# A change to a kernel

A Trainium2 kernel in raw Bass. Each change is traced through the code before it is run; then its result is given, and at the end why.

## The inputs

From the reference program:

~~~python
kernel_name = 'mk_metaformer_d2_conv_nchw256_r2_dd0124'
~~~

The reference program's inputs, by name, type and shape:

~~~text
x: float32 [4, 128, 32, 32]
L0_conv_offset_w: float32 [27, 128, 3, 3]
L0_conv_offset_b: float32 [27]
L0_conv_dcn_w: float32 [128, 128, 3, 3]
L0_ffn_attention_mask: float32 [8, 1, 1, 2048]
L0_ffn_wr: float32 [128, 1]
L0_ffn_br: float32 [1]
L0_ffn_w1: float32 [128, 512]
L0_ffn_b1: float32 [512]
L0_ffn_w2: float32 [512, 128]
L0_ffn_b2: float32 [128]
L1_conv_weight: float32 [128, 128, 3, 3]
L1_ffn_W_gat: float32 [128, 16]
L1_ffn_att_src: float32 [4, 4]
L1_ffn_att_dst: float32 [4, 4]
L1_ffn_b_gat: float32 [16]
L1_ffn_ln_gamma: float32 [16]
L1_ffn_ln_beta: float32 [16]
L1_ffn_W1: float32 [4, 128, 256]
L1_ffn_b1: float32 [4, 256]
L1_ffn_W2: float32 [4, 256, 128]
L1_ffn_b2: float32 [4, 128]
L1_ffn_edge_index: int32 [2, 524288]
~~~

## The kernel

This version passes the check below. Parts that the changes do not touch are left out, as marked.

~~~python
from collections import namedtuple
from contextlib import ExitStack
import numpy as np
import concourse.bass as bass
from concourse import mybir
F32 = mybir.dt.float32
BF16 = mybir.dt.bfloat16
I32 = mybir.dt.int32
ALU = mybir.AluOpType
ACT = mybir.ActivationFunctionType
AX_X = mybir.AxisListType.X
P = 128
IMGS = 4
SIDE = 32
POS = SIDE * SIDE
NODES = IMGS * POS
CHUNK = 512
CHUNKS = NODES // CHUNK
TILES = NODES // P
TAPS = 9
HROWS = SIDE // 2
SRC_T = POS // P
PAD = SIDE + 2
GROUP = 4
WIN = 8
LEAD = 3
OWN_ROWS = SIDE + 2 * LEAD
FAR = 1.9 * 1.9
RING = 3
FILLS = 2 * TAPS + 3
BLOCK_A = 4
X_AT = 3 * WIN * BLOCK_A
KEPT = POS // 2 - 1
HID = 4
EDGES = 524288
ECOLS = EDGES // P
FIRST = 32
KEPT1 = ECOLS // FIRST * 8
FRONT = 5
FRONT_N = ECOLS // FIRST * FRONT
BATCH = 96
BCHUNKS = 64
KEPT2 = BCHUNKS * 8
ROUND = 16
HALFR = ROUND // 2
KEPT_ROUNDS = 7
MAX_BATCHES = -(-ECOLS // BATCH)
MAX_ROUNDS = ECOLS * P // ROUND
LAST = NODES - 1
NONE = -8192.0
KEY_PART = 1024
KEY_STEPS = 10
SURE = 2.0 ** 27
KEY_BIAS = (-1.0, -LAST / 2, (LAST / 2 + 0.25) * SURE, (LAST - 0.5) * SURE)
BIG = 1e30
HEADS = 4
EXPERTS = 4
HE = HEADS * EXPERTS
ROW = HE + HEADS
HIS = TILES
PIECE = 16
PIECES = KEPT1 // PIECE // IMGS
LayerNorm = namedtuple("LayerNorm", "eps mean_ready centred squared var_ready std_ready inv_ready spread normed")
def metaformer_kernel(nc, a, out):
    with ExitStack() as ctx:
        def sb(name, shape, dt=F32):
            return ctx.enter_context(nc.sbuf_tensor(name, shape, dt))
        def sem(name):
            return ctx.enter_context(nc.semaphore(name))
        banks = ctx.enter_context(nc.psum_tensor("banks", [P, 8, CHUNK], F32))
        ps = [banks[:, i, :] for i in range(8)]
        bank_of = lambda i, p=slice(0, P): banks[p, bass.ds(i, 1), :].rearrange("p o c -> p (o c)")
        X = sb("X", [P, CHUNKS, CHUNK])
        T = sb("T", [P, CHUNKS, CHUNK])
        wide_buf = sb("wide_buf", [P, SRC_T * TAPS * P + 4 * GROUP * CHUNK])
        scratch = wide_buf[:, 0:SRC_T * TAPS * P]
        RW = scratch[:, 0:NODES].rearrange("p (i c) -> p i c", c=CHUNK)
        YF = scratch[:, NODES:2 * NODES].rearrange("p (i c) -> p i c", c=CHUNK)
        XP = sb("XP", [P, IMGS, PAD, PAD])
        sq = sb("sq", [P, 2, CHUNK])
        dev = sb("dev", [P, TILES])
        inv = sb("inv", [P, TILES])
        ident = sb("ident", [P, P])
        mean_w = sb("mean_w", [P, P])
        eps = sb("eps", [P, 2])
        k_bias = sb("k_bias", [P, 4])
        ones_b = sb("ones_b", [P, P], BF16)
        later = sb("later", [P, P])
        rows_g = sb("rows_g", [P, 2, HALFR, ROW])
        vals2 = sb("vals2", [P, 2, HALFR, ROW])
        w_off = rows_g[:, :, :, :].rearrange("p a k f -> p (a k f)")[:, 0:TAPS * 32].rearrange("p (k c) -> p k c", c=32)
        b_off = sb("b_off", [32, 1])
        taps_w = sb("taps_w", [P, 2 * TAPS * P])
        w_dcn = taps_w[:, 0:TAPS * P]
        shared = sb("shared", [P, 4096])
        split = lambda t: t.bitcast(BF16).rearrange("p (i c) -> p i c", c=CHUNK)
        HATS = [split(shared[:, 0:2048]), split(shared[:, 2048:4096])]
        sel = sb("sel", [P, 3 * TAPS, P], BF16)
        zero_b = sb("zero_b", [P, CHUNK], BF16)
        ident_b = sb("ident_b", [P, P], BF16)
        neg_x = sb("neg_x", [P, 1])
        neg_y = sb("neg_y", [P, SRC_T])
        y_win = sb("y_win", [P, WIN])
        x_own = sb("x_own", [P, TAPS])
        YT = scratch[:, :].rearrange("p (t k) -> p t k", t=SRC_T)
        ten_flat = wide_buf[:, SRC_T * TAPS * P:]
        TEN = ten_flat.rearrange("p (a b c) -> p a b c", a=4, b=GROUP)
# ... lines 108 to 114 left out
        YTN = ten_flat[:, 3072:3072 + RING * POS].rearrange("p (r t c) -> p r t c", r=RING, t=SRC_T)
        YTE = ten_flat[:, 6144:6144 + 9 * P].rearrange("p (k c) -> p k c", k=TAPS)
# ... lines 117 to 138 left out
        offs = scratch[:, 2 * ECOLS:2 * ECOLS + TILES * 32].rearrange("p (t k) -> p t k", k=32)
        off_rows = sq[0:32, :, :]
        def hat_space(t):
            hats, rest = (t[:, o:o + SRC_T * TAPS * WIN].rearrange("p (a r) -> p a r", r=WIN) for o in (0, 576))
            xs, x_rest = (t[:, o:o + SRC_T * TAPS].rearrange("p (t k) -> p t k", k=TAPS) for o in (1152, 1224))
            cols = [t[:, o:o + 1024].bitcast(BF16).rearrange("p (t k) -> p t k", k=2 * P) for o in (1296, 2320)]
            return hats, rest, xs, x_rest, cols
# ... lines 146 to 159 left out
        N_LEFT, N_A, N_B, N_BATCH, N_EA, N_EB, N_BASE, N_ALL, N_FAR, N_KEPT, N_REST = range(11)
# ... lines 161 to 171 left out
        rounds_d = nc.dram_tensor("rounds_d", (MAX_ROUNDS, P, ROUND), F32, kind="Internal").ap()
        generic_d = nc.dram_tensor("generic_d", (P, MAX_BATCHES * BATCH), F32, kind="Internal").ap()
        table_d = nc.dram_tensor("table_d", (NODES, ROW), F32, kind="Internal").ap()
# ... lines 175 to 204 left out
        score = sb("score", [P, HIS, EXPERTS])
        gate = sb("gate", [P, HIS, EXPERTS])
        pair = shared[:, 0:1024].rearrange("p (a t f) -> p a t f", a=2, t=HIS)
        mid = pads[:, 0:4 * CHUNK].rearrange("p (a b c) -> p a b c", a=2, b=2)
        y_exp = [scratch[:, 0:NODES], scratch[:, NODES:2 * NODES],
                 TEN[:, 0:2, :, :].rearrange("p a b c -> p (a b c)"), TEN[:, 2:4, :, :].rearrange("p a b c -> p (a b c)")]
        y_exp = [y.rearrange("p (i c) -> p i c", c=CHUNK) for y in y_exp]
        def image(t):
            return t[:, :, :].rearrange("p (n h) c -> p n (h c)", n=IMGS)
        x_in, wa_in, wb_in = sem("x_in"), sem("wa_in"), sem("wb_in")
        made = sem("made")
        padded = sem("padded")
        def layer_norm(tag, e):
            return LayerNorm(e, *(sem(f"{tag}_{n}") for n in LayerNorm._fields[1:]))
        ln0, ln1, ln2, ln3 = (layer_norm(f"ln{i}", e) for i, e in enumerate((0, 1, 0, 1)))
        off_ready, off_out, off_turned, offs_ready, prep_chain = (sem(f"off_{n}") for n in ("ready", "out", "turned", "offs", "chain"))
        hats_ready, rows_turned, rows_done, sel_made, far_sel, reps_made = (sem(n) for n in (
            "hats_ready", "rows_turned", "rows_done", "sel_made", "far_sel", "reps_made"))
        x_bc, y_bc, w_done, own_zero = (sem(n) for n in ("x_bc", "y_bc", "w_done", "own_zero"))
        bc_ready, ax_done, rx_done, txm_done = sem("bc_ready"), sem("ax_done"), sem("rx_done"), sem("txm_done")
        abs_done, relu_done, ten_done, main_done = sem("abs_done"), sem("relu_done"), sem("ten_done"), sem("main_done")
        own_ready = sem("own_ready")
        yt_ready, yt_done, res1 = sem("yt_ready"), sem("yt_done"), sem("res1")
        wrb_done = sem("wrb_done")
        rw_ready, rw_done, diag_done, col_done = sem("rw_ready"), sem("rw_done"), sem("diag_done"), sem("col_done")
        cmp_part, cmp_done, rank_ready, kept_done = sem("cmp_part"), sem("cmp_done"), sem("rank_ready"), sem("kept_done")
        h_ready, gelu_done, y_ready, yf_done = sem("h_ready"), sem("gelu_done"), sem("y_ready"), sem("yf_done")
        fin_a, fin_b, res2 = sem("fin_a"), sem("fin_b"), sem("res2")
# ... lines 233 to 239 left out
        batches_known, batch_ready, turned, turned_out, batch_known = (sem(n) for n in (
            "batches_known", "batch_ready", "turned", "turned_out", "batch_known"))
# ... lines 242 to 255 left out
        gates_known, gates_ready, gated, gated_b, res4 = (sem(n) for n in ("gates_known", "gates_ready", "gated", "gated_b", "res4"))
        def spread(engine, half, g):
            ks = slice(GROUP * g, GROUP * (g + 1))
            return engine.tensor_tensor(spread_v[g][half].rearrange("p k (t f) -> p k t f", f=ROW),
                                        oh[half][:, ks, :].unsqueeze(3).to_broadcast([P, GROUP, HIS, ROW]),
                                        vals2[:, half, ks, :].unsqueeze(2).to_broadcast([P, GROUP, HIS, ROW]), ALU.mult)
        def spread_pairs(engine, half, wait):
            spread(engine, half, 1).then_inc(pair_chain, 1)
            wait()
            t = spread_v[1][half]
            return engine.tensor_tensor(t[:, 0:GROUP // 2, :], t[:, 0:GROUP // 2, :], t[:, GROUP // 2:GROUP, :], ALU.add)
        def unit_fills(s):
            k, h = (s // 2 + 1) % TAPS, s % 2
            f = 2 * k + k // 3 + h + (1 if k % 3 else 0)
            yield f, (k, h)
            if h == 1 and k % 3 == 0:
                yield f + 1, (k, 2)
        tap_blocks = (slice(0, BLOCK_A), slice(BLOCK_A, TAPS))
        block_of = lambda k: 0 if k < BLOCK_A else 1
        def x_at(cols, p):
            return cols[:, :, X_AT:X_AT + 3 * TAPS].rearrange("p t (k s) -> p t k s", s=3)[:, :, :, p]
        def y_at(cols, taps, p):
            first = 0 if taps.start == 0 else P
            k = taps.stop - taps.start
            return cols[:, :, first:first + 3 * WIN * k].rearrange("p t (k s r) -> p t k s r", k=k, s=3)[:, :, :, p, :]
        block = ctx.enter_context(nc.Block())
        WA, WB_, WC = 16 * 7, 16 * 8, 16 * 8
# ... lines 283 to 354 left out
        def _(pool):
# ... lines 356 to 395 left out
            def select_rows(taps, at, width, step, first, signal, done):
                rows = sel[:, at:at + width, :].rearrange("p a b -> p (a b)").rearrange("p (k w c) -> p k w c", k=taps, w=WIN if step > 0 else 1)
                for s in range(3):
                    nc.gpsimd.affine_select(out=rows, in_=rows, compare_op=ALU.not_equal, fill=1.0, base=-first - WIN * s,
                                            pattern=[[-3 * WIN, taps], [-step, rows.shape[2]], [0, rows.shape[3]]],
                                            channel_multiplier=1).then_inc(signal, 1)
                    pool.wait_ge(signal, done + s + 1)
# ... lines 403 to 423 left out
            with pool.If(is_far > 0):
# ... lines 425 to 430 left out
                for n in range(IMGS):
                    pool.wait_ge(yt_done, 3 * SRC_T * n + 2)
                    nc.gpsimd.tensor_copy(own_img, image(T)[:, n, :]).then_inc(own_ready, 1)
            with pool.If(is_far < 1):
# ... lines 435 to 437 left out
                with pool.Fori(0, IMGS - 1) as n:
                    pool.wait_ge(yt_ready, FILLS * (n + 1))
                    pool.sem_inc(passed, 1)
                    nc.gpsimd.tensor_copy(own_img, image(T)[:, bass.ds(n + 1, 1), :].rearrange("p o c -> p (o c)")).then_inc(own_ready, 1)
# ... lines 442 to 446 left out
            for i in range(CHUNKS):
                pool.wait_ge(ln1.normed, i + 3)
                nc.gpsimd.tensor_tensor(X[:, i, :], X[:, i, :], T[:, i, :], ALU.add).then_inc(fin_b, 1)
            for n in range(IMGS):
                for h in range(2):
                    i = 2 * n + h
                    pool.wait_ge(ln2.normed, i + 3)
                    nc.gpsimd.tensor_copy(XP[:, n, 1 + HROWS * h:1 + HROWS * (h + 1), 1:1 + SIDE],
                                          T[:, i, :].rearrange("p (r c) -> p r c", c=SIDE)).then_inc(padded, 1)
# ... lines 456 to 464 left out
            def gather(r, idx_ready, used, landed, by_half):
                for half in range(2):
                    pool.wait_ge(idx_ready, 2 * r + half + 2 if by_half else r + 2)
                    pool.sem_inc(passed, 1)
                    pool.wait_ge(used, 2 * r + half + 1)
                    pool.sem_inc(passed, 1)
                    for k in range(HALFR):
                        c = half * HALFR + k
                        pool.indirect_dma_start(rows_g[:, half, k, :], None, table_d,
                                                bass.IndirectOffsetOnAxis(ap=g_idx[:, c:c + 1], axis=0)).then_inc(landed[half], 16)
# ... lines 475 to 491 left out
                pool.wait_ge(gated, EXPERTS * (i + 1) + 2)
                pool.sem_inc(passed, 1)
                for e in (0, 2):
                    nc.gpsimd.tensor_tensor(y_exp[e][:, bass.ds(i, 1), :], y_exp[e][:, bass.ds(i, 1), :],
                                            y_exp[e + 1][:, bass.ds(i, 1), :], ALU.add).then_inc(gated_b, 1)
                pool.wait_ge(gated_b, 3 * i + 2)
                pool.sem_inc(passed, 1)
                nc.gpsimd.tensor_tensor(y_exp[0][:, bass.ds(i, 1), :], y_exp[0][:, bass.ds(i, 1), :],
                                        y_exp[2][:, bass.ds(i, 1), :], ALU.add).then_inc(gated_b, 1)
        @block.scalar
        def _(act):
            def norm(ln, between=None):
                for i in range(CHUNKS):
                    act.wait_ge(ln.centred, i + 3)
                    act.wait_ge(ln.var_ready, i + 1)
                    nc.scalar.activation(sq[:, i % 2, :], T[:, i, :], ACT.Square).then_inc(ln.squared, 1)
                if between is not None:
                    between()
                act.wait_ge(ln.var_ready, CHUNKS + 2)
                nc.scalar.activation(dev[:, :], ps[2][:, 0:TILES], ACT.Sqrt, bias=eps[:, ln.eps:ln.eps + 1]).then_inc(ln.std_ready, 1)
            def key_tests(q):
                cols = bass.ts(q, KEY_PART)
                act.wait_ge(e_step, KEY_STEPS * q + 7)
                act.sem_inc(passed, 1)
                nc.scalar.activation(k_src, src_i[:, cols], ACT.Relu, scale=-float(NODES)).then_inc(k_front, 1)
                act.wait_ge(e_step, KEY_STEPS * q + 8)
                act.sem_inc(passed, 1)
                nc.scalar.activation(k_last, dst_i[:, cols], ACT.Identity, bias=k_bias[:, 0:1], scale=-1.0).then_inc(k_front, 1)
                act.wait_ge(e_step, KEY_STEPS * q + KEY_STEPS)
                act.sem_inc(passed, 1)
                nc.scalar.activation(k_node, dst_i[:, cols], ACT.Abs, bias=k_bias[:, 1:2]).then_inc(k_tests, 1)
                act.wait_ge(k_tests, 2 * q + 1)
                act.sem_inc(passed, 1)
                nc.scalar.activation(k_node, k_node, ACT.Identity, bias=k_bias[:, 2:3], scale=-SURE).then_inc(k_tests, 1)
                act.wait_ge(e_step, KEY_STEPS * (q + 1) + 4)
                act.sem_inc(passed, 1)
                nc.scalar.activation(k_gen, k_src, ACT.Identity, bias=k_bias[:, 3:4], scale=-SURE).then_inc(k_gens, 1)
            act.wait_ge(made, 11)
            norm(ln0, lambda: (act.wait_ge(edges_first, 32), act.sem_inc(passed, 1), key_tests(0)))
            act.wait_ge(edges_in, 32)
            with act.Fori(1, ECOLS // KEY_PART) as q:
# ... lines 533 to 535 left out
            def keep_offsets(n):
                for h in range(2):
                    act.wait_ge(off_ready, 2 * n + h + 1)
                    if n > 0:
                        act.wait_ge(off_turned, n)
                    nc.scalar.activation(off_rows[:, h, :], ps[h][0:32, :], ACT.Identity, bias=b_off[:, :]).then_inc(off_out, 1)
                act.wait_ge(off_turned, n + 1)
                turned_at = ps[2][:, 0:SRC_T * 32].rearrange("p (t k) -> p t k", k=32)
                nc.scalar.copy(offs[:, SRC_T * n:SRC_T * (n + 1), 0:2 * TAPS], turned_at[:, :, 0:2 * TAPS]).then_inc(offs_ready, 1)
                nc.scalar.activation(masks[:, SRC_T * n:SRC_T * (n + 1), :], turned_at[:, :, 2 * TAPS:3 * TAPS], ACT.Sigmoid).then_inc(offs_ready, 1)
            def keep_rows(n, m):
                for h in range(2):
                    for b in range(2):
                        act.wait_ge(rows_turned, 4 * m + 2 * h + b + 1)
                        nc.scalar.copy(HATS[b][:, 2 * n + h, :], ps[4 + 2 * h + b][:, :]).then_inc(rows_done, 1)
# ... lines 551 to 556 left out
            with act.If(is_far > 0):
# ... lines 558 to 561 left out
                with act.Fori(0, IMGS) as n:
                    with act.Fori(0, TAPS) as k:
                        for h in range(2):
                            u = (n * TAPS + k) * 2 + h
                            act.wait_ge(bc_ready, u + 1)
                            act.wait_ge(txm_done, u + 1)
                            nc.scalar.activation(absx[:, h, :], ps[2][:, :], ACT.Abs, bias=neg_x[:, :]).then_inc(ax_done, 1)
                            act.wait_ge(ax_done, u + 2)
                            nc.scalar.activation(absx[:, h, :], absx[:, h, :], ACT.Relu, bias=1.0, scale=-1.0).then_inc(rx_done, 1)
                            for g in range(2):
                                b, v = 2 * h + g, 2 * u + g
# ... lines 573 to 583 left out
                def near_hat(n, s):
                    u, h = n * (2 * TAPS) + s, s % 2
                    act.wait_ge(x_bc, u + 1)
                    act.wait_ge(w_done, u + 1)
                    nc.scalar.activation(hat_x[:, h, :], ps[2][:, :], ACT.Abs, bias=neg_x[:, :]).then_inc(ax_done, 1)
                    act.wait_ge(ax_done, u + 2)
                    nc.scalar.activation(hat_x[:, h, :], hat_x[:, h, :], ACT.Relu, bias=1.0, scale=-1.0).then_inc(rx_done, 1)
                def keep_fills(s, at, free=None):
                    for f, (k, h) in unit_fills(s):
                        e = (f - 3) % FILLS
                        act.wait_ge(yt_ready, at + e + 1)
                        if free is not None:
                            act.wait_ge(main_done, free)
                        tiles = ps[(3, 6)[f % 2]]
                        if h == 2:
                            tiles, out = tiles[:, 0:3 * P], YTE[:, k:k + 3, :]
                        else:
                            out = YTN[:, k % RING, 4 * h:4 * h + 4, :]
                        nc.scalar.copy(out, tiles.rearrange("p (t c) -> p t c", c=P)).then_inc(yt_done, 1)
# ... lines 603 to 615 left out
            with act.Fori(0, IMGS) as n:
                for h in range(2):
                    i = 2 * n + h
                    for c in range(HID):
                        act.wait_ge(h_ready, HID * i + c + 1)
                        nc.scalar.activation(hid[h][:, c, :], ps[4 + c % 2][:, :], ACT.Gelu_apprx_tanh,
                                             bias=f_b1[:, c:c + 1]).then_inc(gelu_done, 1)
                    act.wait_ge(y_ready, i + 1)
                    act.wait_ge(col_done, 1)
                    nc.scalar.activation(YF[:, i, :], ps[6 + h][:, :], ACT.Identity, bias=f_b2[:, :]).then_inc(yf_done, 1)
            norm(ln2)
            act.wait_ge(made2, 5)
            batches = act.value_load(num[0:1, N_BATCH:N_BATCH + 1], min_val=1, max_val=MAX_BATCHES)
            act.sem_inc(turned_out, 2)
            with act.Fori(0, batches) as b:
                act.wait_ge(batch_ready, b + 1)
                for q in range(BATCH // 4):
                    act.wait_ge(turned, b * (BATCH // 4) + q + 2)
                    nc.scalar.activation(routed[:, q * CHUNK:(q + 1) * CHUNK], ps[4 + q % 2][:, :], ACT.Relu,
                                         bias=neg_lo[:, :]).then_inc(turned_out, 1)
            norm(ln3)
            act.wait_ge(rounds_known, 1)
# ... lines 638 to 640 left out
            def hidden(i, e):
                v = EXPERTS * i + e
                act.wait_ge(my_ready, v + 1)
                for c in range(2):
                    act.wait_ge(mid_ready, 2 * v + c + 1)
                    nc.scalar.activation(mid[:, e % 2, c, :], ps[2 + c][:, :], ACT.Gelu, bias=m_b1[:, e, c:c + 1]).then_inc(mid_done, 1)
            def expert_out(i, e):
                v = EXPERTS * i + e
                act.wait_ge(my_ready, v + 3)
                nc.scalar.activation(y_exp[e][:, i, :], ps[4 + e % 2][:, :], ACT.Identity, bias=m_b2[:, e:e + 1]).then_inc(my_done, 1)
            with act.Fori(0, CHUNKS) as i:
                hidden(i, 0)
# ... lines 653 to 661 left out
            act.wait_ge(f_ask, 1)
            nc.scalar.activation(cand[:, :, :], cand[:, :, :], ACT.Exp).then_inc(f_exp, 1)
            act.wait_ge(f_ask, 2)
            nc.scalar.activation(s_max[:, :, :], s_max[:, :, :], ACT.Exp).then_inc(f_exp, 1)
            act.wait_ge(f_ask, 3)
            nc.scalar.activation(stat[:, 1, :], stat[:, 1, :], ACT.Sqrt, bias=eps[:, 1:2]).then_inc(f_exp, 1)
            act.wait_ge(f_ask, 4)
            nc.scalar.activation(gate[:, :, :], gate[:, :, :], ACT.Exp).then_inc(f_exp, 1)
        @block.vector
        def _(dve):
            def norm(ln, res, credit, between=(None, None)):
                dve.sem_inc(ln.centred, 2)
                with dve.Fori(0, IMGS) as n:
                    for h in range(2):
                        i = 2 * n + h
                        if res is not None:
                            dve.wait_ge(res, i + credit + 1)
                        dve.wait_ge(ln.mean_ready, i + 1)
                        nc.vector.tensor_tensor(T[:, i, :], X[:, i, :], ps[h][:, :], ALU.subtract).then_inc(ln.centred, 1)
                if between[0] is not None:
                    between[0]()
                dve.wait_ge(ln.std_ready, 1)
                nc.vector.reciprocal(inv[:, :], dev[:, :]).then_inc(ln.inv_ready, 1)
                if between[1] is not None:
                    between[1]()
                dve.sem_inc(ln.normed, 2)
                with dve.Fori(0, IMGS) as n:
                    for h in range(2):
                        i = 2 * n + h
                        dve.wait_ge(ln.spread, i + 1)
                        nc.vector.tensor_tensor(T[:, i, :], T[:, i, :], ps[6 + h][:, :], ALU.mult).then_inc(ln.normed, 1)
            def chained(s_, first=0, apart=False):
                n = [0]
                def run(ins):
                    n[0] += 1
                    ins.then_inc(s_, 1)
                    dve.wait_ge(s_, first + n[0])
                    if apart:
                        dve.sem_inc(passed, 1)
                return run, n
            def make_keys(q):
                cols = bass.ts(q, KEY_PART)
                run, n = chained(e_step, KEY_STEPS * q + KEY_STEPS)
# ... lines 705 to 718 left out
            def first_keys():
                dve.wait_ge(edges_first, 32)
                make_keys(0)
            def second_keys():
                dve.wait_ge(edges_in, 32)
                make_keys(1)
# ... lines 725 to 741 left out
            def hats(n):
                hat, rest, xs, x_rest, cols = near_space
                cols = cols[n % 2]
                dve.wait_ge(offs_ready, 2 * n + 2)
                if n >= 2:
                    dve.wait_ge(rows_turned, 4 * (n - 1))
# ... lines 748 to 858 left out
            def weights(n, k, h):
                u = (n * TAPS + k) * 2 + h
                dve.wait_ge(rx_done, u + 1)
                dve.wait_ge(ten_done, 2 * u + 2)
                nc.vector.tensor_tensor(txm[:, h, :], absx[:, h, :], ps[3][:, :], ALU.mult).then_inc(txm_done, 1)
                dve.wait_ge(txm_done, u + 3)
                for g in range(2):
                    b, v = 2 * h + g, 2 * u + g
                    dve.wait_ge(relu_done, v + 1)
                    nc.vector.tensor_tensor(TEN[:, b, :, :], TEN[:, b, :, :],
                                            txm[:, h:h + 1, :].to_broadcast([P, GROUP, CHUNK]), ALU.mult).then_inc(ten_done, 1)
            def one_hot(n, k, h):
                u = PIECES * n + 2 * k + h
                dve.wait_ge(piece_added, u + 1)
                cols = bass.ds(u * PIECE, PIECE)
                nc.vector.tensor_tensor(oh_lo[:, h, :, :], lo_b[:, cols].unsqueeze(1).to_broadcast([P, P, PIECE]),
                                        lane_rep, ALU.is_equal)
                nc.vector.tensor_tensor(oh_hi[:, h, :, :], hi_b[:, cols].unsqueeze(1).to_broadcast([P, HIS, PIECE]),
                                        lane_rep[:, 0:HIS, :], ALU.is_equal).then_inc(piece_made, 1)
            def image_sums(n):
                dve.wait_ge(piece_added, PIECES * (n + 1) + 2)
                nc.vector.tensor_tensor(to_last[:, :], to_last[:, :], ps[7][:, 0:HIS], ALU.add).then_inc(shares_added, 1)
                for h in range(2):
                    i = 2 * n + h
                    nc.vector.tensor_tensor(X[:, i, :], X[:, i, :], ps[4 + h][:, :], ALU.add).then_inc(res1, 1)
# ... lines 884 to 935 left out
                def near_unit(n, s):
                    u, h = n * (2 * TAPS) + s, s % 2
                    dve.wait_ge(rx_done, u + 1)
                    dve.wait_ge(y_bc, u + 1)
                    dve.wait_ge(main_done, u + 1)
                    nc.vector.tensor_tensor(near_w[s % RING], banks[:, 0:2, :],
                                            hat_x[:, h:h + 1, :].to_broadcast([P, 2, CHUNK]), ALU.mult).then_inc(w_done, 1)
                    if s < PIECES:
                        one_hot(n, s // 2, h)
                    if s == 0:
                        with dve.If(n > 0):
                            last_sums(nc.s_assert_within(n - 1, 0, IMGS - 2, skip_runtime_bounds_check_because="n is above 0 here"))
                def last_sums(n):
                    dve.wait_ge(main_done, 2 * TAPS * (n + 1) + RING)
                    dve.sem_inc(passed, 1)
                    image_sums(n)
# ... lines 952 to 1006 left out
            BATCH_STEPS = 22
# ... lines 1008 to 1104 left out
            def decode(step, idx_ready, part=slice(0, ROUND)):
                step(nc.vector.tensor_scalar(g_int[:, part], round_k[:, part], -1.0, None, ALU.add))
                step(nc.vector.tensor_scalar(g_idx[:, part], g_int[:, part], LAST, None, ALU.bitwise_and))
                step(nc.vector.tensor_scalar(g_int[:, part], g_int[:, part], 12, None, ALU.arith_shift_right))
                step(nc.vector.tensor_copy(g_hi[:, part], g_int[:, part]))
                dve.sem_inc(idx_ready, 1)
# ... lines 1111 to 1118 left out
            def pick(step, half, first, out):
                k4 = out.shape[2]
                grid = sel_p[:, 2048 - HALFR * k4 * HIS:2048].rearrange("p (k f t) -> p k f t", k=HALFR, f=k4)
                step(nc.vector.tensor_tensor(grid, oh[half][:, :, :].unsqueeze(2).to_broadcast([P, HALFR, k4, HIS]),
                                             per_hi[:, first:first + k4, :].unsqueeze(1).to_broadcast([P, HALFR, k4, HIS]), ALU.mult))
                step(nc.vector.tensor_reduce(out, grid, AX_X, ALU.add))
            def one_hot_hi(half, hs):
                return nc.vector.tensor_tensor(oh[half][:, :, :], hs.unsqueeze(2).to_broadcast([P, HALFR, HIS]),
                                               lanes.unsqueeze(1).to_broadcast([P, HALFR, HIS]), ALU.is_equal)
            def kept_at(r, half):
                return kept_rows[:, bass.ds(r * (ROUND * ROW) + half * (HALFR * ROW), HALFR * ROW)].rearrange("p (k f) -> p k f", f=ROW)
# ... lines 1130 to 1296 left out
            dve.sem_inc(gates_known, 1)
            dve.wait_ge(my_done, 2 + CHUNKS * EXPERTS)
            dve.sem_inc(gated, 2)
            def gate_outputs(i):
                for e in range(EXPERTS):
                    v = EXPERTS * i + e
                    dve.wait_ge(gates_ready, v + 1)
                    nc.vector.tensor_tensor(y_exp[e][:, i, :], y_exp[e][:, i, :], ps[6 + e % 2][:, :], ALU.mult).then_inc(gated, 1)
            def add_outputs(i):
                dve.wait_ge(gated_b, 3 * i + 3)
                nc.vector.tensor_tensor(X[:, i, :], X[:, i, :], y_exp[0][:, i, :], ALU.add).then_inc(res4, 1)
            gate_outputs(0)
            with dve.Fori(1, CHUNKS) as i:
                gate_outputs(i)
                add_outputs(i - 1)
            add_outputs(CHUNKS - 1)
        @block.tensor
        def _(pe):
            def mm(o, l, r, start, stop, **kw):
                return nc.tensor.matmul(o, l, r, start=start, stop=stop, **kw)
            def norm(ln, res, credit):
                pe.sem_inc(ln.var_ready, 2)
                for i in range(CHUNKS + 2):
                    if i < CHUNKS:
                        if res is not None:
                            pe.wait_ge(res, i + credit + 1)
                        pe.wait_ge(ln.centred, i + 1)
                        mm(ps[i % 2][:, :], mean_w[:, :], X[:, i, :], True, True).then_inc(ln.mean_ready, 1)
                    if i >= 2:
                        pe.wait_ge(ln.squared, i - 1)
                        for j in range(CHUNK // P):
                            t = (i - 2) * (CHUNK // P) + j
                            last = mm(ps[2][:, t:t + 1], sq[:, i % 2, j * P:(j + 1) * P], mean_w[:, 0:1], True, True)
                        last.then_inc(ln.var_ready, 1)
                pe.wait_ge(ln.inv_ready, 1)
                for i in range(CHUNKS):
                    pe.wait_ge(ln.normed, i + 1)
                    for j in range(CHUNK // P):
                        t = i * (CHUNK // P) + j
                        last = mm(ps[6 + i % 2][:, j * P:(j + 1) * P], inv[:, t:t + 1].to_broadcast([P, P]), ident[:, :], True, True)
                    last.then_inc(ln.spread, 1)
            pe.wait_ge(x_in, 16 * IMGS)
            pe.wait_ge(made, 11)
            norm(ln0, None, 0)
            pe.wait_ge(wa_in, WA)
            pe.wait_ge(padded, CHUNKS)
            pe.wait_ge(made, 17)
            def conv(w, m, done):
                with pe.Fori(0, IMGS) as n:
                    for h in range(2):
                        for k in range(TAPS):
                            dy, dx = divmod(k, 3)
                            last = mm(bank_of(2 * n + h, slice(0, m)), w[:, k, :],
                                      XP[:, n, HROWS * h + dy:HROWS * h + dy + HROWS, dx:dx + SIDE], k == 0, k == TAPS - 1)
                        last.then_inc(done, 1)
            for n in range(IMGS):
                for h in range(2):
                    if n > 0:
                        pe.wait_ge(off_out, 2 * n + h - 1)
                    for k in range(TAPS):
                        dy, dx = divmod(k, 3)
                        last = mm(ps[h][0:32, :], w_off[:, k, :],
                                  XP[:, n, HROWS * h + dy:HROWS * h + dy + HROWS, dx:dx + SIDE], k == 0, k == TAPS - 1)
                    last.then_inc(off_ready, 1)
                if n > 0:
                    pe.wait_ge(offs_ready, 2 * n)
                for h in range(2):
                    pe.wait_ge(off_out, 2 * n + h + 1)
                    for j in range(4):
                        last = nc.tensor.transpose(ps[2][:, (4 * h + j) * 32:(4 * h + j + 1) * 32],
                                                   off_rows[:, h, j * P:(j + 1) * P], ident[0:32, 0:32])
                last.then_inc(off_turned, 1)
            def turn_rows(m, cols):
                pe.wait_ge(hats_ready, m + 1 if m < IMGS else m + 2)
                for h in range(2):
                    for b in range(2):
                        if m > 0:
                            pe.wait_ge(rows_done, 4 * (m - 1) + 2 * h + b + 1)
                        for j in range(4):
                            last = mm(ps[4 + 2 * h + b][:, j * P:(j + 1) * P], cols[:, 4 * h + j, b * P:(b + 1) * P], ident_b[:, :], True, True)
                        last.then_inc(rows_turned, 1)
            for n in range(IMGS):
                turn_rows(n, near_space[4][n % 2])
            def broadcast(n, k, h):
                u = (n * TAPS + k) * 2 + h
                pe.wait_ge(abs_done, 2 * u + 2)
                mm(ps[h][:, :], sel[:, k, :], HATS[block_of(k)][:, 2 * n + h, :], True, True)
                pe.wait_ge(ax_done, u + 1)
                mm(ps[2][:, :], sel[:, 2 * TAPS + k, :], HATS[0][:, 2 * n + h, :], True, True)
                pe.wait_ge(txm_done, u + 2)
                mm(ps[3][:, :], sel[:, TAPS + k, :], HATS[block_of(k)][:, 2 * n + h, :], True, True).then_inc(bc_ready, 1)
            def sample(n, k, h):
                u = (n * TAPS + k) * 2 + h
                for g in range(2):
                    v = 2 * u + g
                    pe.wait_ge(ten_done, v + 5)
                    for j in range(GROUP):
                        last = mm(ps[4 + h][:, :], YT[:, GROUP * g + j, k * P:(k + 1) * P], TEN[:, 2 * h + g, j, :], False, False,
                                  skip_group_check=True)
                    last.then_inc(main_done, 1)
# ... lines 1397 to 1410 left out
            def add_piece(n, k, h):
                pe.wait_ge(piece_made, PIECES * n + 2 * k + h + 1)
                for c in range(PIECE):
                    last = mm(ps[7][:, 0:HIS], oh_lo[:, h, :, c], oh_hi[:, h, :, c], k + h + c == 0,
                              2 * k + h == PIECES - 1 and c == PIECE - 1)
                last.then_inc(piece_added, 1)
            is_far = pe.value_load(num[0:1, N_FAR:N_FAR + 1], min_val=0, max_val=1)
            with pe.If(is_far > 0):
# ... lines 1419 to 1423 left out
                with pe.Fori(0, IMGS) as n:
# ... lines 1425 to 1430 left out
                    for q in range(3 * SRC_T):
# ... lines 1432 to 1434 left out
                        mm(ps[6 + q % 2][:, 0:w], own_img[:, t * P:(t + 1) * P], w_dcn[:, g * CHUNK:g * CHUNK + w],
                           True, True).then_inc(yt_ready, 1)
                    pe.wait_ge(yt_done, 3 * SRC_T * (n + 1) + 2)
                    for k in range(TAPS):
                        broadcast(n, k, 1)
# ... lines 1440 to 1448 left out
            def near_broadcast(n, s):
                u, (k, h) = n * (2 * TAPS) + s, divmod(s, 2)
                pe.wait_ge(ax_done, u + 1)
                mm(ps[2][:, :], sel[:, 2 * TAPS + k, :], HATS[0][:, 2 * n + h, :], True, True).then_inc(x_bc, 1)
                pe.wait_ge(w_done, u + 2)
                for v in range(2):
                    last = mm(ps[1 - v][:, :], sel[:, 2 * k + v, :], HATS[block_of(k)][:, 2 * n + h, :], True, True)
                last.then_inc(y_bc, 1)
            def own_tile(k, t):
                first = (4 * t + k // 3) * SIDE
                return own_rows[:, first:first + P]
            def make_fills(s, at):
                for f, (k, h) in unit_fills(s):
                    e = (f - 3) % FILLS
                    if not isinstance(at, int) or at + e >= 2:
                        pe.wait_ge(yt_done, at + e - (1 if f else 0))
                    bank = ps[(3, 6)[f % 2]]
                    if h == 2:
                        last = mm(bank[:, 0:3 * P], own_tile(k, SRC_T), w_dcn[:, k * P:(k + 3) * P], True, True)
                    else:
                        for j in range(4):
                            last = mm(bank[:, j * P:(j + 1) * P], own_tile(k, 4 * h + j), w_dcn[:, k * P:(k + 1) * P], True, True)
                    last.then_inc(yt_ready, 1)
            def near_sample(n, s):
                u, (k, h) = n * (2 * TAPS) + s, divmod(s, 2)
                pe.wait_ge(yt_done, FILLS * n + 2 * k + k // 3 + (1 if k % 3 else 0) + 2 + (1 if h and k % 3 == 0 else 0))
                pe.wait_ge(w_done, u + 3)
                w = near_w[s % RING].rearrange("p v (j c) -> p (v j) c", c=P)
                for j in range(5):
                    t = 4 * h + j
                    tile = YTN[:, k % RING, t, :] if t < SRC_T else YTE[:, k, :]
                    blocks = [b for b in (j - 1, 4 + j) if 0 <= b - 4 * (b == 4 + j) < 4]
                    a, z = blocks[0], blocks[-1]
                    last = mm(ps[4 + h][:, max(j - 1, 0) * P:min(j + 1, 4) * P], tile,
                              w[:, a:z + 1:max(z - a, 1), :], False, False, skip_group_check=True)
                last.then_inc(main_done, 1)
            with pe.If(is_far < 1):
# ... lines 1486 to 1489 left out
                with pe.Fori(0, IMGS) as n:
                    near_broadcast(n, 0)
                    for s in range(2 * TAPS):
                        if s + 1 < 2 * TAPS:
                            near_broadcast(n, s + 1)
                        if s == 0:
                            pe.wait_ge(res1, 2 * n + 2)
                            for b in range(2):
                                mm(ps[4 + b][:, :], zero_b[:, 0:P], zero_b[:, :], True, False, skip_group_check=True)
                        if s == 1:
                            pe.wait_ge(shares_added, n + 1)
                        if s == 2 * TAPS - 2:
                            pe.wait_ge(own_ready, n + 2)
                        make_fills(s, FILLS * n + 3)
                        if 0 < s <= PIECES:
                            add_piece(n, *divmod(s - 1, 2))
                        near_sample(n, s)
                pe.nop()
            norm(ln1, res1, 2)
            pe.wait_ge(wrb_done, 1)
            with pe.Fori(0, IMGS) as n:
                for h in range(2):
                    i = 2 * n + h
                    pe.wait_ge(ln1.normed, i + 3)
                    pe.wait_ge(rw_done, i + 1)
                    mm(ps[h][:, :], wr_b[:, :], T[:, i, :], True, True).then_inc(rw_ready, 1)
            with pe.Fori(0, IMGS) as n:
                for h in range(2):
                    i = 2 * n + h
                    for c in range(HID):
                        pe.wait_ge(gelu_done, HID * i + c + 1)
# ... lines 1521 to 1536 left out
            with pe.Fori(0, batches) as b:
                pe.wait_ge(batch_in, b * 16 + 16)
                for q in range(BATCH // 4):
                    pe.wait_ge(turned_out, b * (BATCH // 4) + q + 1)
                    for j in range(4):
                        last = nc.tensor.transpose(ps[4 + q % 2][:, j * P:(j + 1) * P],
                                                   batch_k[:, 4 * q + j:4 * q + j + 1].to_broadcast([P, P]), ident[:, :])
                    last.then_inc(turned, 1)
            pe.wait_ge(turned_out, batches * (BATCH // 4) + 2)
            pe.sem_inc(passed, 1)
            pe.wait_ge(padded, 2 * CHUNKS)
            conv(w_conv, P, cv_ready)
            pe.wait_ge(rounds_known, 1)
            pe.wait_ge(res3, 2 + 3)
            norm(ln3, res3, 2)
            pe.wait_ge(wc_in, WC)
            pe.wait_ge(ln3.normed, 2 + CHUNKS)
            for t in range(TILES):
                i, j = divmod(t, CHUNK // P)
                last = mm(ps[0][:, t * HE:(t + 1) * HE], T[:, i, j * P:(j + 1) * P], w_gat[:, :], True, True)
            last.then_inc(feat_ready, 1)
            def hidden(i, e):
                v = EXPERTS * i + e
                for c in range(2):
                    pe.wait_ge(mid_done, 2 * v + c + 1)
                    mm(ps[2 + c][:, :], m_w1[:, e, c * P:(c + 1) * P], T[:, i, :], True, True).then_inc(mid_ready, 1)
            def expert_out(i, e):
                v = EXPERTS * i + e
                pe.wait_ge(mid_done, 2 * v + 4)
                pe.wait_ge(my_done, v + 1)
                for c in range(2):
                    last = mm(ps[4 + e % 2][:, :], m_w2[:, e, c, :], mid[:, e % 2, c, :], c == 0, c == 1)
                last.then_inc(my_ready, 1)
# ... lines 1570 to 1602 left out
_WEIGHTS = {
# ... lines 1604 to 1613 left out
def kernel(**inputs):
# ... lines 1615 to 1635 left out
    a = {k: nc.dram_tensor(f"in_{k}", v.shape, mybir.dt.from_np(v.dtype), kind="ExternalInput").ap()
         for k, v in arrays.items()}
    out = nc.dram_tensor("out_x", (IMGS, P, SIDE, SIDE), F32, kind="ExternalOutput").ap()
# ... lines 1639 to 1642 left out
~~~

## The check

Each version is built for the chip and then run in the instruction-level simulator with its race detector on. The run must end, and the outputs must be finite and agree with the reference within bounds. A version can fail by a data race, a semaphore race, a deadlock, NaN or inf, wrong values, a read of memory that it has not written, or a refusal by the build. The simulator fills memory that was never written with NaN and refuses most reads of bytes that still belong to an earlier tile.

## Change 1, to the kernel above

~~~diff
--- before.py
+++ after.py
@@ -60,7 +60,7 @@
 HIS = TILES
 PIECE = 16
 PIECES = KEPT1 // PIECE // IMGS
-LayerNorm = namedtuple("LayerNorm", "eps mean_ready centred squared var_ready std_ready inv_ready spread normed")
+LayerNorm = namedtuple("LayerNorm", "eps turns mean_ready centred squared var_ready std_ready inv_ready spread normed")
 def metaformer_kernel(nc, a, out):
     with ExitStack() as ctx:
         def sb(name, shape, dt=F32):
@@ -78,7 +78,10 @@
         YF = scratch[:, NODES:2 * NODES].rearrange("p (i c) -> p i c", c=CHUNK)
         XP = sb("XP", [P, IMGS, PAD, PAD])
         sq = sb("sq", [P, 2, CHUNK])
-        dev = sb("dev", [P, TILES])
+        shared_buf = sb("shared", [P, 4096])
+        warm = sb("warm", [P, 2])
+        squares = shared_buf[:, 0:3072].rearrange("p (i c) -> p i c", c=CHUNK)
+        stds = shared_buf[:, 3072:4096].rearrange("p (g c) -> p g c", g=2)
         inv = sb("inv", [P, TILES])
         ident = sb("ident", [P, P])
         mean_w = sb("mean_w", [P, P])
@@ -92,7 +95,7 @@
         b_off = sb("b_off", [32, 1])
         taps_w = sb("taps_w", [P, 2 * TAPS * P])
         w_dcn = taps_w[:, 0:TAPS * P]
-        shared = sb("shared", [P, 4096])
+        shared = shared_buf
         split = lambda t: t.bitcast(BF16).rearrange("p (i c) -> p i c", c=CHUNK)
         HATS = [split(shared[:, 0:2048]), split(shared[:, 2048:4096])]
         sel = sb("sel", [P, 3 * TAPS, P], BF16)
@@ -214,10 +217,11 @@
         x_in, wa_in, wb_in = sem("x_in"), sem("wa_in"), sem("wb_in")
         made = sem("made")
         padded = sem("padded")
-        def layer_norm(tag, e):
-            return LayerNorm(e, *(sem(f"{tag}_{n}") for n in LayerNorm._fields[1:]))
-        ln0, ln1, ln2, ln3 = (layer_norm(f"ln{i}", e) for i, e in enumerate((0, 1, 0, 1)))
-        off_ready, off_out, off_turned, offs_ready, prep_chain = (sem(f"off_{n}") for n in ("ready", "out", "turned", "offs", "chain"))
+        turned_stds = sem("turned_stds")
+        def layer_norm(tag, e, turns):
+            return LayerNorm(e, turns, *(sem(f"{tag}_{n}") for n in LayerNorm._fields[2:]))
+        ln0, ln1, ln2, ln3 = (layer_norm(f"ln{i}", e, 2 * i) for i, e in enumerate((0, 1, 0, 1)))
+        off_ready, off_out, off_turned, offs_ready = (sem(f"off_{n}") for n in ("ready", "out", "turned", "offs"))
         hats_ready, rows_turned, rows_done, sel_made, far_sel, reps_made = (sem(n) for n in (
             "hats_ready", "rows_turned", "rows_done", "sel_made", "far_sel", "reps_made"))
         x_bc, y_bc, w_done, own_zero = (sem(n) for n in ("x_bc", "y_bc", "w_done", "own_zero"))
@@ -501,14 +505,23 @@
         @block.scalar
         def _(act):
             def norm(ln, between=None):
-                for i in range(CHUNKS):
+                nc.scalar.activation(warm[:, 0:1], eps[:, ln.eps:ln.eps + 1], ACT.Sqrt)
+                def square(i):
                     act.wait_ge(ln.centred, i + 3)
-                    act.wait_ge(ln.var_ready, i + 1)
-                    nc.scalar.activation(sq[:, i % 2, :], T[:, i, :], ACT.Square).then_inc(ln.squared, 1)
+                    if i >= 6:
+                        act.wait_ge(ln.var_ready, 1)
+                    nc.scalar.activation(squares[:, i % 6, :], T[:, i, :], ACT.Square).then_inc(ln.squared, 1)
+                def deviation(g):
+                    act.wait_ge(ln.var_ready, g + 1)
+                    nc.scalar.activation(stds[:, g, :], ps[4 + g][:, :], ACT.Sqrt, bias=eps[:, ln.eps:ln.eps + 1]).then_inc(ln.std_ready, 1)
+                for i in range(6):
+                    square(i)
+                deviation(0)
+                for i in range(6, CHUNKS):
+                    square(i)
                 if between is not None:
                     between()
-                act.wait_ge(ln.var_ready, CHUNKS + 2)
-                nc.scalar.activation(dev[:, :], ps[2][:, 0:TILES], ACT.Sqrt, bias=eps[:, ln.eps:ln.eps + 1]).then_inc(ln.std_ready, 1)
+                deviation(1)
             def key_tests(q):
                 cols = bass.ts(q, KEY_PART)
                 act.wait_ge(e_step, KEY_STEPS * q + 7)
@@ -671,25 +684,23 @@
         def _(dve):
             def norm(ln, res, credit, between=(None, None)):
                 dve.sem_inc(ln.centred, 2)
-                with dve.Fori(0, IMGS) as n:
-                    for h in range(2):
-                        i = 2 * n + h
-                        if res is not None:
-                            dve.wait_ge(res, i + credit + 1)
-                        dve.wait_ge(ln.mean_ready, i + 1)
-                        nc.vector.tensor_tensor(T[:, i, :], X[:, i, :], ps[h][:, :], ALU.subtract).then_inc(ln.centred, 1)
+                for i in range(CHUNKS):
+                    if res is not None:
+                        dve.wait_ge(res, i + credit + 1)
+                    dve.wait_ge(ln.mean_ready, i + 1)
+                    nc.vector.tensor_tensor(T[:, i, :], X[:, i, :], ps[i % 2][:, :], ALU.subtract).then_inc(ln.centred, 1)
                 if between[0] is not None:
                     between[0]()
-                dve.wait_ge(ln.std_ready, 1)
-                nc.vector.reciprocal(inv[:, :], dev[:, :]).then_inc(ln.inv_ready, 1)
-                if between[1] is not None:
-                    between[1]()
                 dve.sem_inc(ln.normed, 2)
-                with dve.Fori(0, IMGS) as n:
-                    for h in range(2):
-                        i = 2 * n + h
+                for g in range(2):
+                    dve.wait_ge(turned_stds, ln.turns + g + 1)
+                    nc.vector.reciprocal(inv[:, 16 * g:16 * (g + 1)].rearrange("p (c j) -> p j c", c=4),
+                                         ps[3][:, :].rearrange("p (j c r) -> p j c r", j=4, c=4)[:, :, :, 0]).then_inc(ln.inv_ready, 1)
+                    if g == 0 and between[1] is not None:
+                        between[1]()
+                    for i in range(4 * g, 4 * (g + 1)):
                         dve.wait_ge(ln.spread, i + 1)
-                        nc.vector.tensor_tensor(T[:, i, :], T[:, i, :], ps[6 + h][:, :], ALU.mult).then_inc(ln.normed, 1)
+                        nc.vector.tensor_tensor(T[:, i, :], T[:, i, :], ps[6 + i % 2][:, :], ALU.mult).then_inc(ln.normed, 1)
             def chained(s_, first=0, apart=False):
                 n = [0]
                 def run(ins):
@@ -1315,26 +1326,45 @@
             def mm(o, l, r, start, stop, **kw):
                 return nc.tensor.matmul(o, l, r, start=start, stop=stop, **kw)
             def norm(ln, res, credit):
-                pe.sem_inc(ln.var_ready, 2)
-                for i in range(CHUNKS + 2):
-                    if i < CHUNKS:
-                        if res is not None:
-                            pe.wait_ge(res, i + credit + 1)
+                def mean(i):
+                    if res is not None:
+                        pe.wait_ge(res, i + credit + 1)
+                    if i >= 2:
                         pe.wait_ge(ln.centred, i + 1)
-                        mm(ps[i % 2][:, :], mean_w[:, :], X[:, i, :], True, True).then_inc(ln.mean_ready, 1)
-                    if i >= 2:
-                        pe.wait_ge(ln.squared, i - 1)
-                        for j in range(CHUNK // P):
-                            t = (i - 2) * (CHUNK // P) + j
-                            last = mm(ps[2][:, t:t + 1], sq[:, i % 2, j * P:(j + 1) * P], mean_w[:, 0:1], True, True)
-                        last.then_inc(ln.var_ready, 1)
-                pe.wait_ge(ln.inv_ready, 1)
-                for i in range(CHUNKS):
+                    mm(ps[i % 2][:, :], mean_w[:, :], X[:, i, :], True, True).then_inc(ln.mean_ready, 1)
+                def variance(g):
+                    pe.wait_ge(ln.squared, 4 * g + 4)
+                    for c in range(4):
+                        last = mm(ps[4 + g][32 * c:32 * (c + 1), :], mean_w[:, 0:32], squares[:, (4 * g + c) % 6, :], True, True)
+                    last.then_inc(ln.var_ready, 1)
+                def turn(g):
+                    pe.wait_ge(ln.std_ready, g + 1)
+                    if g > 0:
+                        pe.wait_ge(ln.inv_ready, g)
+                    for j in range(4):
+                        last = nc.tensor.transpose(ps[3][:, j * P:(j + 1) * P], stds[:, g, j * P:(j + 1) * P], ident[:, :])
+                    last.then_inc(turned_stds, 1)
+                def spread(i):
+                    pe.wait_ge(ln.inv_ready, i // 4 + 1)
                     pe.wait_ge(ln.normed, i + 1)
                     for j in range(CHUNK // P):
                         t = i * (CHUNK // P) + j
-                        last = mm(ps[6 + i % 2][:, j * P:(j + 1) * P], inv[:, t:t + 1].to_broadcast([P, P]), ident[:, :], True, True)
+                        last = nc.tensor.transpose(ps[6 + i % 2][:, j * P:(j + 1) * P], inv[:, t:t + 1].to_broadcast([P, P]), ident[:, :])
                     last.then_inc(ln.spread, 1)
+                for i in range(5):
+                    mean(i)
+                variance(0)
+                for i in range(5, CHUNKS):
+                    mean(i)
+                turn(0)
+                spread(0)
+                spread(1)
+                variance(1)
+                spread(2)
+                spread(3)
+                turn(1)
+                for i in range(4, CHUNKS):
+                    spread(i)
             pe.wait_ge(x_in, 16 * IMGS)
             pe.wait_ge(made, 11)
             norm(ln0, None, 0)
@@ -1504,7 +1534,9 @@
                         if 0 < s <= PIECES:
                             add_piece(n, *divmod(s - 1, 2))
                         near_sample(n, s)
+                pe.wait_ge(yt_done, FILLS * IMGS + 3)
                 pe.nop()
+            pe.wait_ge(res1, 2 + CHUNKS)
             norm(ln1, res1, 2)
             pe.wait_ge(wrb_done, 1)
             with pe.Fori(0, IMGS) as n:
~~~

### Trace

**Step 1. The hunks.**
- `LayerNorm` gains the field `turns`.
- `dev` goes. `warm` [P, 2], `squares` (6 slots of 512) and `stds` (2 of 512) appear, the last two inside `shared_buf`. `shared` becomes another name for that buffer.
- Semaphore `turned_stds` is added and `prep_chain` goes. `turns` is 0, 2, 4, 6.
- ACT `norm`: a warming Sqrt, squares into 6 slots, then `deviation(g)` from `ps[4 + g]` into `stds`.
- DVE `norm`: unrolled; reciprocal per group from `ps[3]`; `between[1]` after the first reciprocal.
- PE `norm`: means to banks 0/1, variances to 4/5, turns to 3, spreads to 6/7.
- PE before ln1: waits on `yt_done` (near branch) and `res1`.

**Step 2. Names and space.** The buffer "shared" is still allocated once, earlier. `dev` frees 128 bytes a partition and `warm` takes 8. Semaphores are one out, one in. Uses of `dev` or `prep_chain` in left-out lines cannot be seen; the printed lines have none after the change.

**Step 3. Means.** `mean(i)` waits `ln.centred >= i + 1` from i = 2. DVE gives credit 2, so i = 2 needs subtraction 0, the last reader of `ps[0]`; i = 7 needs 8, subtraction 5, on bank 1. For i = 0 and 1 the old waits for 1 and 2 are gone; the DVE credit met them, so they meant that DVE had entered the norm. What now guards banks 0 and 1? In ln0 nothing has used them. In ln1 the near weights read `banks[:, 0:2, :]`, and PE's last `near_sample` (u = 71) waits `w_done` 74, which with the credit of 2 used by `near_broadcast` is unit 71's own weights. In ln3 PE waits `res3 >= 5`, three conv chunks drained past the credit, so banks 0 to 2. For ln2 the call is left out; nothing printed shows a late reader.

**Step 4. Squares ring.** `square(0..5)` fill slots 0 to 5, each after `centred >= i + 3`, its own subtraction. `variance(0)` waits `squared >= 4` and reads slots 0 to 3. `square(6)` and `square(7)` reuse slots 0 and 1 after `var_ready >= 1`, which the last of PE's four in-order matmuls raises. `variance(1)` waits 8 and reads (4+c)%6 = 4, 5, 0, 1. No slot is overwritten early.

**Step 5. Variance legality.** The stationary `mean_w[:, 0:32]` gives 32 output rows, at partitions 0, 32, 64, 96. The Trainium skill's PSUM page says that a starting matmul clears only the bank and quadrants it writes, so four starts in one bank on separate quadrants do not disturb one another. All 128 partitions of `ps[4 + g]` are written before ACT reads [128, 512] of it. Nothing there is left unwritten.

**Step 6. Layout through the turn.** Row 32c + r of `stds[:, g, :]` is chunk 4g + c, by position. Transposing block j gives `ps[3][p, j*128 + 32c + r]`. The view `(j c r)` with r = 0 is [P, j, c]. The output `inv[:, 16g:16g+16]` viewed `(c j) -> p j c` puts it at 16g + 4c + j. Spread uses t = 4i + j; for i = 5, j = 2, t = 22, and 16 + 4·1 + 2 = 22. It agrees. A transpose of the broadcast column has out[f, p] = inv[p], the same matrix as before, and the batch loop already transposes a `to_broadcast` operand.

**Step 7. Banks 3, 6, 7 inside a norm.** `turn(1)` waits `inv_ready >= 1`, so the first reciprocal has read `ps[3]`. `spread(i)` waits `normed >= i + 1` with credit 2: i = 2 needs multiply 0, i = 7 needs multiply 5. `turned_stds` reaches 2 per norm: ln0 waits 1, 2; ln3 waits 7, 8. Only PE raises it, in order.

**Step 8. T in place.** Multiply 0 overwrites `T[:, 0, :]`. Could `square(0)` still be reading? The chain spread ← `inv_ready` ← `turned_stds` ← `std_ready` ← `var_ready` ← `squared >= 4` covers group 0, and `squared >= 8` covers group 1. X is likewise safe in ln1: Pool's add waits `normed`, after all means and subtractions.

**Step 9. Does ln0 hang with the key work between?** The ln0 call on DVE is left out; suppose `first_keys` and `second_keys` are the two hooks. `second_keys` would run after reciprocal 0 and before any multiply, and need `key_tests(1)`, which ACT issues only after `deviation(1)`. That needs `variance(1)`, which PE issues after `spread(0)` and `spread(1)`. Those two need `inv_ready` 1 and `normed` 1 and 2, met by the credit raised before the group loop. `squared` 8 comes before ACT's `between`. So `deviation(1)` proceeds without a multiply. `spread(2)` and the rest wait later for DVE. `first_keys` pairs with ACT's `between` after all squares, which need only `var_ready` 1; `variance(0)` stands before `mean(5)`. There is no cycle.

**Step 10. ln1 entry.** Bank 3 and bank 6 hold fills that ACT copies. Fills f per image number 21, plus 3 for tap 0 before the loop: 3 + 84 = 87 = `FILLS * IMGS + 3`. `near_sample(0, 0)` waits 2 for two fills, so there is no credit in `yt_done`. PE already demands up to 85 in its last `make_fills`; the remaining two depend on ACT's uniform `keep_fills` loop, partly left out. All `main_done` increments precede the new wait, so ACT is not held by PE. `res1`: credit 2 (image 0 waits 2) plus 8 is 10 = `2 + CHUNKS`, which `mean(7)` asked for before too. This orders `image_sums`' reads of banks 4 and 5 before `variance`. Bank 7 is covered by DVE's order before `inv_ready`.

**Step 11. ln2 and ln3 banks 3 to 5.** In ln2 ACT's gelu reads of 4/5 precede its squares on a FIFO engine, and `variance(0)` waits those squares. Afterwards the batch transposes write 4/5 after `std_ready` 2 was waited for. The conv writes bank 3 after `spread(4)` waited `inv_ready` 2. In ln3, `variance(0)` writes bank 4 after `mean(4)` waited `res3 >= 7`, five chunks drained; bank 3 and bank 5 come after `mean(7)`.

**Step 12. Bytes of `shared`.** HATS overlap `squares` and `stds`. ACT writes HATS after `rows_turned`, raised by PE after its ln0 reads. In ln1 ACT's first square follows a mean that PE issued after its last HATS read. `pair` belongs to the late stage. Other views of `shared`, for example key buffers live beside ln0 or routing buffers beside ln2, would lie in left-out lines; no printed line places one there.

**Step 13. `warm`.** It reads `eps` after `made >= 11`, which the old Sqrt relied on too; its output is never read, only ACT writes it, and between one norm's write of it and the next ACT waits `var_ready`, which PE raises after waiting `squared` from ACT's later squares.

**Step 14. Forecast.** No printed line yields a fault: counts, layout, slots and bank hand-overs close. The riskiest new access is `variance` writing `ps[4]` in ln1, closed by `pe.wait_ge(res1, 2 + CHUNKS)`. What stays open is hidden use of `shared` or of banks 3 to 5 during a norm, which would show as a race. The version is expected to pass.

Verdict before the run: it passes the check (chance of passing: 73 in 100).

### Result

The version passed the check. It also gave the right result on a Trainium2 chip.

## Why change 1 passed

A near version failed with a data race:

~~~text
PsumBankConflict: PSUM bank conflict (core 0): DVE READ(banks) and the earlier PE WRITE(banks) both use PSUM bank 2, partitions 0-31, and nothing orders them: the earlier instruction is PE instruction #2353 and engine DVE is only synchronized with PE instructions through #2350.
Prior Instruction I-7624 :  PE Matmult wait:S[res2]>=3 out=[dt.float32@banks_set+1024:[[4096, 128], [1, 512]]] in=[dt.float32@X_set+1024:[[4096, 128], [1, 512]], dt.float32@mean_w_set:[[128, 128], [1, 128]]] start_tensor_calc=True stop_tensor_calc=True tile_size=(128, 128) tile_position=(0, 0)  update:S[ln2_mean_ready]++1
[cut]
~~~

From that version to this one (the hunks that bear on the fault; 4 others are left out):

~~~diff
--- before.py
+++ after.py
@@ -689,5 +689,5 @@
                         dve.wait_ge(res, i + credit + 1)
                     dve.wait_ge(ln.mean_ready, i + 1)
-                    nc.vector.tensor_tensor(T[:, i, :], X[:, i, :], ps[i % 3][:, :], ALU.subtract).then_inc(ln.centred, 1)
+                    nc.vector.tensor_tensor(T[:, i, :], X[:, i, :], ps[i % 2][:, :], ALU.subtract).then_inc(ln.centred, 1)
                 if between[0] is not None:
                     between[0]()
@@ -1330,11 +1330,11 @@
                     if res is not None:
                         pe.wait_ge(res, i + credit + 1)
-                    if i >= 3:
-                        pe.wait_ge(ln.centred, i)
-                    mm(ps[i % 3][:, :], mean_w[:, :], X[:, i, :], True, True).then_inc(ln.mean_ready, 1)
+                    if i >= 2:
+                        pe.wait_ge(ln.centred, i + 1)
+                    mm(ps[i % 2][:, :], mean_w[:, :], X[:, i, :], True, True).then_inc(ln.mean_ready, 1)
                 def variance(g):
                     pe.wait_ge(ln.squared, 4 * g + 4)
                     for c in range(4):
-                        last = mm(ps[3 + g][32 * c:32 * (c + 1), :], mean_w[:, 0:32], squares[:, (4 * g + c) % 6, :], True, True)
+                        last = mm(ps[4 + g][32 * c:32 * (c + 1), :], mean_w[:, 0:32], squares[:, (4 * g + c) % 6, :], True, True)
                     last.then_inc(ln.var_ready, 1)
                 def turn(g):
~~~

The passing version holds because banks 0 and 1 are the only banks that a norm can write before DVE has entered it; other work uses these two as well, and that they are free on entry to ln2 is shown by the pass, not by a printed line. Means go to `ps[i % 2]`, and from the third one PE first waits: `if i >= 2:` / `pe.wait_ge(ln.centred, i + 1)`. With the credit of 2, `mean(2)` needs `centred` 3, so subtraction 0 of that norm is done and DVE has left its earlier work. Variances in banks 4 and 5 wait for `squared`, which follows the subtractions. Turns in bank 3 come later still.

The near version used `ps[i % 3]` and waited only `if i >= 3:`. Its message names a PE matmul that waits `S[res2]>=3`, reads `X_set+1024`, writes `banks_set+1024` (1024 / 512 = bank 2) and raises `ln2_mean_ready`: `mean(2)` of ln2, which has no `centred` wait there. DVE was synchronized with PE only through #2350, short of #2353. The DVE reader is not named. It is likely an earlier read of bank 2 in left-out code, since the subtraction itself waits for `mean_ready` 3. In the passing version no access of the norm touches bank 2. The rule, from the message and the PSUM skill page, is that a bank shared by two engines must be ordered by bank and quadrant.

The trace in hindsight. The forecast was right. Step 3 decides it: it saw that the first two means lost their proof that DVE had entered the norm, checked banks 0 and 1 for ln0, ln1 and ln3, and left ln2 open because its call is left out. That is exactly the norm in which the near version broke, with a third unguarded mean in bank 2. Step 14 named `ps[4]` in ln1 as riskiest; the near run points to the mean banks on entry to ln2 instead. The recounts hold: `w_done` 74, `res1` 10, 3 + 84 = 87 fills, a last demand of 85, t = 22. Steps 2, 9, 10 and 12 rest partly on left-out lines; the pass settles their doubts for the checked inputs.

To carry over. When a norm's PSUM banks are reassigned or its first waits are loosened, list for each bank the first write that PE can issue before the other engine enters the norm, and find the wait that orders it after that engine's last earlier read of the bank.
